# A change to a kernel

A Trainium2 kernel in raw Bass. Each change is traced through the code before it is run; then its result is given, and at the end why.

## The inputs

From the reference program:

~~~python
kernel_name = 'mk_early_fusion_embed_d1_tok_img768_r4_2223f8'
~~~

The reference program's inputs, by name, type and shape:

~~~text
x: float32 [32, 3, 84, 84]
x_txt: int32 [32, 128]
L0_tok_conv_w: float32 [192, 3, 16, 16]
L0_tok_conv_b: float32 [192]
L0_tok_pos_table: float32 [1024, 192]
L0_txt_turns: float32 [50257, 8]
L0_txt_poly_coeffs: float32 [8, 5, 192]
L0_txt_pos_table: float32 [512, 192]
L0_txt_ln_gamma: float32 [192]
L0_txt_ln_beta: float32 [192]
L0_attn_qkv_w: float32 [576, 192]
L0_attn_qkv_b: float32 [576]
L0_attn_proj_w: float32 [192, 192]
L0_attn_proj_b: float32 [192]
L0_ffn_Wg: float32 [3, 192]
L0_ffn_W1: float32 [3, 192, 768]
L0_ffn_b1: float32 [3, 768]
L0_ffn_W2: float32 [3, 768, 192]
L0_ffn_b2: float32 [3, 192]
~~~

## The kernel

This version passes the check below. Parts that the changes do not touch are left out, as marked.

~~~python
from contextlib import ExitStack
import numpy as np
import concourse.bass as bass
from concourse import mybir
ALU = mybir.AluOpType
ACT = mybir.ActivationFunctionType
F32 = mybir.dt.float32
BF16 = mybir.dt.bfloat16
I16 = mybir.dt.int16
I32 = mybir.dt.int32
AX = mybir.AxisListType.X
RMAX = bass.bass_isa.ReduceOp.max
P = 128
B, NI, NT = 32, 25, 128
N = NI + NT
T = B * N
IW = N - 32
ID = 32 - NI
C = 192
CK = (128, 64)
G = B // 4
NTILE = B + G
H, HD = 12, 16
HT = H // 4
RT = H + HT
E, FF = 3, 768
KI = 6
FT = FF // P
BIG = 3.0e38
# ... lines 30 to 34 left out
def ds(start, size):
    return bass.ds(start, size)
class Ctx:
    def __init__(self, nc, stack, dram):
        self.nc, self.stack, self.d = nc, stack, dram
    def sb(self, name, shape, dt=F32, stack=None):
        return (stack or self.stack).enter_context(self.nc.sbuf_tensor(name, shape, dt))
    def ps(self, name, shape, dt=F32, stack=None):
        return (stack or self.stack).enter_context(self.nc.psum_tensor(name, shape, dt))
    def sem(self, name):
        return self.stack.enter_context(self.nc.semaphore(name))
# ... lines 46 to 209 stand in the diff
def chained(eng, sem):
    seq = [0]
    def link(ins):
        seq[0] += 1
        ins.then_inc(sem, 1)
        eng.wait_ge(sem, seq[0])
    return link
# ... lines 217 to 223 left out
def quant_inputs(k, m):
    nc, d = k.nc, k.d
    xnT, ident, xqT, wqT = m["xnT"], m["ident"], m["xqT"], m["wqT"]
    with ExitStack() as st:
        sb = lambda n, s, t=F32: k.sb(n, s, t, st)
# ... lines 229 to 231 left out
        mm1, mm2 = sb("mm1", [P, 2]), sb("mm2", [P, 2])
# ... lines 233 to 242 left out
            def _(sp):
                for t, n in ((wc, "wc"), (wp, "wp"), (wd, "wd")):
                    sp.dma_start(t[:, :, :], d[n]).then_inc(in_w, 16)
                sp.dma_start(m["biasp"][:, :], d["biasp"]).then_inc(in_w, 16)
                sp.dma_start(m["biasd"][:, :], d["biasd"]).then_inc(in_w, 16)
                sp.wait_ge(in_w, 80)
            @block.gpsimd
            def _(pool):
                pool.wait_ge(xr, 1)
                pool.partition_all_reduce(mm2[:, :], mm1[:, :], P, RMAX).then_inc(xred, 1)
            @block.scalar
            def _(act):
                act.wait_ge(chmm, 1)
                act.activation(lng[:, :], cs[:, :], ACT.Ln).then_inc(lns, 1)
                act.activation(lnw[:, :], wmax[:, :], ACT.Ln).then_inc(lns, 1)
                act.wait_ge(cs_raw, 1)
                act.activation(cs[:, :], lng[:, :], ACT.Exp).then_inc(lns, 1)
# ... lines 260 to 342 left out
def range_h(k, m):
    nc = k.nc
    xqT, wqT = m["xqT"], m["wqT"]
    NCH, W = 24, T // 24
    with ExitStack() as st:
        sb = lambda n, s, t=F32: k.sb(n, s, t, st)
        top, low = sb("top", [P, 5, NCH]), sb("low", [P, 5, NCH])
        hm, mm1, mm2 = sb("hm", [P, 2, 5]), sb("hm1", [P, 2]), sb("hm2", [P, 2])
# ... lines 351 to 354 left out
            def _(pe):
                with pe.Fori(0, NCH // 2) as i:
                    for u in range(2):
                        pe.wait_ge(seen, i * 4 + 2 * u + 2)
                        for t in range(5):
                            for kt in range(2):
                                mm = pe.matmul(ph[:, u, t, 0:W], m["wdT"][:, kt, t * P:(t + 1) * P],
                                               xqT[:, kt, ds(i * (2 * W) + u * W, W)], start=(kt == 0), stop=(kt == 1))
                        mm.then_inc(prod, 1)
            @block.gpsimd
            def _(pool):
                pool.wait_ge(hr, 1)
                pool.partition_all_reduce(mm2[:, :], mm1[:, :], P, RMAX).then_inc(hred, 1)
# ... lines 368 to 387 left out
def quant_qkv(k, m):
    nc, d = k.nc, k.d
    xqT, xqI, wqT, qk, vt, vi = (m[x] for x in ("xqT", "xqI", "wqT", "qk", "vt", "vi"))
    NCH, W = B // 2, 2 * N
    with ExitStack() as st:
        sb = lambda n, s, t=F32: k.sb(n, s, t, st)
        qi = sb("qi", [P, 2, 3, W], I16)
        ones, diag, rows, ident = sb("ones_v", [P, P]), sb("diag_v", [P, 2, 3, P]), sb("rows_v", [P, 2, C]), m["ident"]
# ... lines 396 to 405 left out
        with nc.Block() as block:
# ... lines 407 to 427 left out
                def body(i, z):
                    pe.wait_ge(vrows, 2)
                    pe.wait_ge(v_scaled, i + 1)
                    v_product(z, lambda w, kt: xqT[:, kt, ds(i * W + w * N, NT)])
                    if not (isinstance(i, int) and i == NCH - 1):
                        q_product(i + 1)
# ... lines 434 to 438 left out
            def _(act):
                with act.Fori(0, NCH) as i:
                    for u in range(2):
                        act.wait_ge(q_prod, i * 2 + u + 1)
                        act.wait_ge(q_done, i * 2 + u + 1)
                        for t in range(3):
                            j = 3 * u + t
                            ins = act.activation(qi[:, u, t, :], pq[:, u, t, 0:W], ACT.Identity, scale=m["ap"][:, j:j + 1], bias=m["biasp"][:, j:j + 1])
                        ins.then_inc(q_int, 1)
            @block.vector
            def _(v):
# ... lines 450 to 455 left out
                for j, col in enumerate((m["ap"], m["biasp"])):
                    for t in range(3):
                        ins = v.tensor_scalar(diag[:, j, t, :], ident[:, :], col[:, 6 + t:7 + t], None, ALU.mult)
# ... lines 459 to 475 left out
                def v_shift(z, n):
                    v.wait_ge(v_scaled, n + 3)
                    v.tensor_tensor(v16[:, z, :, :], vf[:, z, :, :], both(1), ALU.add).then_inc(v_int, 1)
                def v_limit(z, n, out, scale):
                    v.wait_ge(v_int, n + 1)
                    v.tensor_scalar(out.rearrange("p w (h f) -> p (w h) f", f=32)[:, :, 0:HD],
                                    v16[:, z, :, :].rearrange("p w (h f) -> p (w h) f", f=HD), cap, scale, ALU.min, ALU.mult).then_inc(v_done, 1)
                def body(i, z):
                    q_limit(i, 0)
                    v_scale(z, i)
                    q_limit(i, 1)
                    v_shift(z, i)
                    v_limit(z, i, vt[:, ds(i * 2, 2), :], V_UNIT)
                chunks(v, body)
                v.wait_ge(unit_set, 4)
                for g in range(G // 2):
                    v_scale(g % 2, NCH + g)
# ... lines 493 to 507 stand in the diff
    def load(self, sp, n, u):
        self.free(sp, n, u)
        for j in range(4):
            r = slice(32 * j, 32 * j + 32)
            sp.dma_start(self.kb[r, u, :, j, :], self.m["qk"][r, n, HT:2 * HT, :]).then_inc(self.loaded[u], 16)
            if not self.placing:
                sp.dma_start(self.qb[r, u, :, j, :], self.m["qk"][r, n, 0:HT, IW:N]).then_inc(self.loaded[u], 16)
    def place(self, pool, n, u):
        self.free(pool, n, u)
        for j in range(4):
            r = slice(32 * j, 32 * j + 32)
            ins = pool.tensor_copy(self.qb[r, u, :, j, :], self.m["qk"][r, n, 0:HT, IW:N])
        ins.then_inc(self.placed, 1)
    def ready(self, pe, n, half, u):
        pe.wait_ge(self.loaded[u], (half + 1) * (64 if self.placing else 128))
        if self.placing:
            pe.wait_ge(self.placed, n + 1)
    def scores_at(self, pe, n, u, i, bank):
        qk = self.m["qk"]
        for w in range(3):
            t, j = divmod(3 * i + w, 4)
            lhs, rhs = (qk[:, n, t, 0:NT], self.kb[:, u, t, j, :]) if t < HT else \
                (self.qb[:, u, w, :, :].rearrange("p j n -> p (j n)"), qk[:, n, HT + w, :])
            mm = pe.matmul(bank[:, w * N:(w + 1) * N], lhs, rhs, start=True, stop=True)
        mm.then_inc(self.scored, 1)
def range_scores(k, m):
# ... lines 534 to 560 stand in the diff
                    for u in range(2):
# ... lines 562 to 567 stand in the diff
                        dst = vbd.rearrange("p (g c) t j f -> p g c t j f", c=4)[32 * j:32 * j + 32, :, c, :, j, :]
                        src = m["vi"].rearrange("p g (t j f) -> p g t j f", j=4, f=32)[32 * c:32 * c + 32, :, :, j, :]
# ... lines 570 to 600 stand in the diff
                v.tensor_scalar(mm1[:, :], mm1[:, :], con[:, 0:1], None, ALU.mult).then_inc(sr, 1)
                v.wait_ge(sred, 1)
# ... lines 603 to 625 left out
def attention(k, m):
    NB = RT // 3
    HALF = 8
# ... lines 629 to 635 stand in the diff
        oct_, pw = sb("octave", [P, RT, N], I16), sb("pow2", [P, RT, N], I16)
        ex, ph = sb("expo", [P, 2, RT, N]), sb("p_floor", [P, RT, N], I16)
        tot, inv, cap = sb("total", [P, RT]), sb("inv_total", [P, RT]), sb("top_weight", [P, RT])
# ... lines 639 to 642 left out
        banks, rem = k.ps("at_banks", [P, 3, 512], F32, st), k.ps("at_rem", [P, 2, 512], F32, st)
        pT, po = k.ps("at_pT", [P, 2, 1024], BF16, st), k.ps("at_out", [P, 512], F32, st)
        sem = lambda *names: (k.sem("at_" + y) for y in names)
        step_done, evicted, clipped, oct_done, pw_done, rem_done, sq_done = sem("step_done", "evicted", "clipped", "oct_done", "pw_done", "rem_done", "sq_done")
        e_done, tot_done, inv_done, hit_done, cap_done, w_done, ph_done, f_done = sem("e_done", "tot_done", "inv_done", "hit_done", "cap_done", "w_done", "ph_done", "f_done")
        pi_done, pt_done, pj_done, tr_done, ev_done, pv_done, out_done, vs_done = sem("pi_done", "pt_done", "pj_done", "tr_done", "ev_done", "pv_done", "out_done", "vs_done")
# ... lines 649 to 660 left out
        def first(n, count):
            return isinstance(n, int) and n < count
# ... lines 663 to 669 stand in the diff
                    for u in range(2):
                        s.load(sp, i * 2 + u, u)
            @block.tensor
            def _(pe):
                pe.wait_ge(step_done, 1)
                def scores(n, u, half, which):
                    for b in which:
                        if b == 0:
                            s.ready(pe, n, half, u)
                        if not (first(n, 1) and b < 3):
                            pe.wait_ge(evicted, n * NB + ROOM[b])
                        s.scores_at(pe, n, u, b, banks[:, b % 3, :])
                def body(i, kk):
                    y = batch(i, kk, 3)
                    if y is not None:
                        n, u, _ = y
                        for b in range(NB):
# ... lines 687 to 689 left out
                            if not (first(n, 1) and b < 2):
                                pe.wait_ge(ev_done, n * NB + b - 1)
# ... lines 692 to 702 left out
                    if y is not None:
# ... lines 704 to 706 left out
                        for b in range(NB):
                            if not (first(n, 1) and b < 2):
                                pe.wait_ge(sq_done, n * NB + b - 1)
                            tiles = lambda a: a[:, 3 * b:3 * b + 3, :].rearrange("p w n -> p (w n)")
                            out = rem[:, (u + b) % 2, 0:3 * N]
                            pe.matmul(out, identb[:, :], tiles(below), start=True, stop=False)
                            pe.matmul(out, step[:, :], tiles(oct_).bitcast(BF16), start=False, stop=True).then_inc(rem_done, 1)
# ... lines 714 to 716 left out
                    if y is not None:
                        n, u, _ = y
                        pe.wait_ge(ev_done, n * NB + NB)
# ... lines 720 to 723 left out
                        for t in range(HT):
                            lhs = vbd[:, n, t, :, :].rearrange("p j f -> p (j f)")
                            pe.matmul(po[:, t * N:t * N + NT], lhs, piT[:, t, :], start=(t == 0), stop=False, skip_group_check=True)
                            pe.matmul(po[:, t * N + NT:(t + 1) * N], lhs, pjT[:, t, ID:32], start=False, stop=False, skip_group_check=True)
                            for j in range(4):
                                h = 4 * t + j
                                mm = pe.matmul(po[32 * j:32 * j + 32, t * N:(t + 1) * N], vs[:, h * 32:h * 32 + 32], ptT[:, h, :],
# ... lines 731 to 739 stand in the diff
                    y = batch(i, kk, 3)
                    if y is not None:
# ... lines 742 to 744 left out
                        act.activation(vs[:, :], vt[:, n, :], ACT.Copy).then_inc(vs_done, 1)
                        for b in range(NB):
                            act.wait_ge(tr_done, n * NB + b + 1)
                            slot = (u + b) % 2
                            if b < NB - 1:
                                act.activation(ptT[:, 3 * b:3 * b + 3, 0:NT], pT[:, slot, 0:3 * P].rearrange("p (j n) -> p j n", n=P), ACT.Copy).then_inc(ev_done, 1)
                            else:
                                act.activation(ptT[:, :, NT:N], pT[:, slot, 0:3 * P].rearrange("p (h n) -> p h n", n=32)[:, :, ID:32], ACT.Copy)
                                act.activation(piT[:, :, :], pT[:, slot, 3 * P:6 * P].rearrange("p (j n) -> p j n", n=P), ACT.Copy).then_inc(ev_done, 1)
                    y = batch(i, kk, 1)
                    if y is not None:
# ... lines 756 to 759 left out
                        for b in range(NB):
                            act.wait_ge(rem_done, n * NB + b + 1)
                            act.activation(ex[:, u, 3 * b:3 * b + 3, :].rearrange("p w n -> p (w n)"), rem[:, (u + b) % 2, 0:3 * N], ACT.Square,
                                           bias=c(5)).then_inc(sq_done, 1)
                    y = batch(i, kk, 0)
                    if y is not None:
# ... lines 766 to 768 left out
                        for b in range(NB):
                            act.wait_ge(s.scored, n * NB + b + 1)
                            for w in range(3):
                                t = 3 * b + w
                                ins = act.activation(dist[:, t, :], banks[:, b % 3, w * N:(w + 1) * N], ACT.Relu,
                                                     scale=c(0), bias=rmax[:, n, t:t + 1])
# ... lines 775 to 782 left out
            def _(v):
                v.tensor_scalar(step[:, :], identb[:, :], c(1), -2.0 ** 118, ALU.mult, ALU.mult).then_inc(step_done, 1)
                halves = (slice(0, HALF), slice(HALF, RT))
                def body(i, kk):
# ... lines 787 to 848 left out
    Hres, ident, identb, qh, qo, qp = (m[x] for x in ("H", "ident", "identb", "qh", "qo", "qp"))
    CH = B // 2
    with ExitStack() as st:
        sb = lambda n, s, t=F32: k.sb(n, s, t, st)
# ... lines 853 to 855 left out
        row, brow, pad = sb("pj_row", [P, C]), sb("pj_brow", [P, C]), sb("pj_pad", [P, 2])
        mm = [sb(f"pj_mm{i}", [P, 2]) for i in range(4)]
# ... lines 858 to 860 left out
        pw, pr, py = k.ps("pj_pw", [P, 1024], BF16, st), k.ps("pj_pr", [P, 512], F32, st), k.ps("pj_py", [P, 4, 512], F32, st)
# ... lines 862 to 866 left out
            def _(sp):
                sp.dma_start(wraw[:, :, :], k.d["wproj"]).then_inc(loaded, 16)
                sp.dma_start(brow[:, :], k.d["projb"]).then_inc(loaded, 16)
                sp.dma_start(pad[:, :], k.d["pad"]).then_inc(loaded, 16)
            @block.gpsimd
            def _(pool):
                for i in range(2):
                    pool.wait_ge(red, i + 1)
                    pool.partition_all_reduce(mm[2 * i + 1][:, :], mm[2 * i][:, :], P, RMAX).then_inc(redd, 1)
# ... lines 876 to 943 left out
                def collect(slot, n, out):
                    v.wait_ge(y_acc, n + 1)
                    v.tensor_tensor(out, py[:, slot, 0:2 * C].rearrange("p (w c) -> p w c", c=C), both(row), ALU.mult).then_inc(y_mul, 1)
                    v.wait_ge(y_mul, n + 3)
                    v.tensor_tensor(out, out, both(brow), ALU.add).then_inc(y_out, 1)
# ... lines 949 to 964 left out
    stats, aggr, kept, passed = sem
# ... lines 966 to 977 left out
    d, Hres, ident = k.d, m["H"], m["ident"]
    xh, xl, w1h, w1l, w2h, w2l, sel, gw, gwi = (m[x] for x in ("xh", "xl", "w1h", "w1l", "w2h", "w2l", "sel", "gw", "gwi"))
    with ExitStack() as st:
        sb = lambda n, s, t=F32: k.sb(n, s, t, st)
        w1, w2, wg = sb("f_w1", [P, 2, E, FF]), sb("f_w2", [P, E, FT, C]), sb("f_wg", [P, 2, E])
        stat, mv4, mv = sb("f_stat", [P, 4, 6]), sb("f_mv4", [P, 4, 2]), sb("f_mv", [P, NTILE, 2])
        rstd, root, newt = sb("f_rstd", [P, NTILE]), sb("f_root", [P, NTILE]), sb("f_newt", [P, NTILE])
        xn = sb("f_xn", [P, 2, 4, C])
        sums, sumx, gp, ones = sb("f_sums", [P, 2, 2, B]), sb("f_sum", [P, 2, B]), sb("f_gp", [P, 2, E, B]), sb("f_ones", [P, P])
        lg, mx, tot, hit, one = sb("f_lg", [P, E, B]), sb("f_mx", [P, B]), sb("f_tot", [P, B]), sb("f_hit", [P, 2, B]), sb("f_one", [P, B])
        ptx, pim, pg = k.ps("f_ptx", [P, 2, 512], F32, st), k.ps("f_pim", [P, 2, 512], F32, st), k.ps("f_pg", [P, 512], F32, st)
        loaded, var, rooted, xn_done, xt_ps, xt_hi, xt_out, zeroed, gready, gps, eready, edone = (
            k.sem("f_" + x) for x in ("loaded", "var", "rooted", "xn_done", "xt_ps", "xt_hi", "xt_out", "zeroed", "gready", "gps", "eready", "edone"))
        w_hi, st_sems = k.sem("f_w_hi"), [k.sem("f_st" + x) for x in ("stats", "aggr", "kept", "passed")]
        text = lambda a, kt, g: a[0:CK[kt], kt, ds(g * (4 * N), 4 * N)].rearrange("p (v n) -> p v n", n=N)[:, :, 0:NT]
        image = lambda a, kt, g: a[0:CK[kt], kt, ds(g * (4 * N), 4 * N)].rearrange("p (v n) -> p v n", n=N)[:, :, NT:N]
        ptext = lambda kt: ptx[0:CK[kt], kt, :].rearrange("p (v n) -> p v n", n=P)
        pimage = lambda kt: pim[0:CK[kt], kt, 0:P].rearrange("p (v n) -> p v n", n=32)[:, :, ID:32]
# ... lines 996 to 998 left out
            def _(sp):
                sp.dma_start(w1[:, :, :, :], d["w1"]).then_inc(loaded, 16)
                sp.dma_start(w2[:, :, :, :], d["w2"]).then_inc(loaded, 16)
                sp.dma_start(wg[:, :, :], d["wg"]).then_inc(loaded, 16)
                sp.dma_start(m["b2"][:, :, :], d["b2"]).then_inc(loaded, 16)
                sp.dma_start(m["b2c"][:, :, :], d["b2c"]).then_inc(loaded, 16)
            @block.gpsimd
            def _(pool):
                pool.memset(xh[64:P, 1, :], 0.0).then_inc(zeroed, 1)
                pool.memset(xl[64:P, 1, :], 0.0).then_inc(zeroed, 1)
                pool.wait_ge(zeroed, 2)
                pool.memset(xh[64:65, 1, :], 1.0).then_inc(zeroed, 1)
# ... lines 1011 to 1095 left out
def newton(v, link, var, root, tmp, rstd):
    link(v.reciprocal(tmp, root))
    link(v.tensor_tensor(tmp, tmp, var, ALU.mult))
    link(v.tensor_tensor(tmp, tmp, root, ALU.add))
    link(v.tensor_scalar(tmp, tmp, 0.5, None, ALU.mult))
    link(v.reciprocal(rstd, tmp))
def experts(k, m):
    out, Hres = k.d["out"], m["H"]
    xh, xl, w1h, w1l, w2h, w2l, sel, gw, gwi, b2 = (m[x] for x in ("xh", "xl", "w1h", "w1l", "w2h", "w2l", "sel", "gw", "gwi", "b2"))
    with ExitStack() as st:
        sb = lambda n, s, t=F32: k.sb(n, s, t, st)
# ... lines 1107 to 1112 left out
        g_room, passed = k.sem("e_g_room"), k.sem("e_passed")
# ... lines 1114 to 1127 left out
        with k.nc.Block() as block:
# ... lines 1129 to 1187 left out
            def _(v):
# ... lines 1189 to 1196 left out
                def body(c, kk):
# ... lines 1198 to 1226 left out
def build(nc, d):
    with ExitStack() as stack:
# ... lines 1229 to 1231 left out
        m["ident"] = k.sb("ident", [P, P])
# ... lines 1233 to 1239 left out
        att2 = ExitStack()
        m["rmax"] = k.sb("rmax", [P, B, RT], F32, att2)
        m["vt"], m["vi"] = k.sb("vt", [P, B, 3 * P], BF16, att2), k.sb("vi", [P, G, 3 * P], BF16, att2)
        mid = ExitStack()
        with mid:
# ... lines 1245 to 1247 left out
            m["xnT"] = m["qkflat"][:, 0:4 * T].bitcast(F32).rearrange("p (t n) -> p t n", t=2)
            embed(k, m)
            quant_inputs(k, m)
            range_h(k, m)
# ... lines 1252 to 1257 stand in the diff
            project(k, m)
        m["xh"], m["xl"] = k.sb("xh", [P, 2, T], BF16), k.sb("xl", [P, 2, T], BF16)
        m["w1h"], m["w1l"] = k.sb("w1h", [P, 2, E, FF], BF16), k.sb("w1l", [P, 2, E, FF], BF16)
# ... lines 1261 to 1264 left out
def layout(i):
# ... lines 1266 to 1271 left out
    r["wimg"] = f["L0_tok_conv_w"].reshape(C, 768).T.reshape(KI, P, C).transpose(1, 0, 2)
    side = np.searchsorted(np.arange(1 / 32, 1.0, 1 / 32, dtype=np.float32), np.arange(0.0, 1.0 - 1e-6, 0.2, dtype=np.float32), side="right")
    pos = np.zeros((32, C), np.float32)
    pos[32 - NI:] = f["L0_tok_pos_table"][(side[:, None] * 32 + side).reshape(-1)]
    r["posimg"] = np.tile(pos, (4, 1))
    rows = lambda a: np.broadcast_to(a, (P, a.shape[-1]))
    r["convb"], r["gamma"], r["beta"] = rows(f["L0_tok_conv_b"]), rows(f["L0_txt_ln_gamma"]), rows(f["L0_txt_ln_beta"])
    r["postxt"] = f["L0_txt_pos_table"][:NT]
    cf = np.zeros((P, C), np.float32)
# ... lines 1281 to 1286 stand in the diff
    wc[:C] = qw.T
    r["wc"] = wc.reshape(2, P, 3 * C).transpose(1, 0, 2)
    wp, bp = np.zeros((3 * H, 32, C), np.float32), np.zeros((3 * H, 32), np.float32)
    wp[:, :HD], bp[:, :HD] = qw.reshape(3 * H, HD, C), qb.reshape(3 * H, HD)
# ... lines 1291 to 1321 left out
~~~

## The check

Each version is built for the chip and then run in the instruction-level simulator with its race detector on. The run must end, and the outputs must be finite and agree with the reference within bounds. A version can fail by a data race, a semaphore race, a deadlock, NaN or inf, wrong values, a read of memory that it has not written, or a refusal by the build. The simulator fills memory that was never written with NaN and refuses most reads of bytes that still belong to an earlier tile.

## Change 1, to the kernel above

~~~diff
--- before.py
+++ after.py
@@ -46,164 +46,213 @@
 def embed(k, m):
     nc, d = k.nc, k.d
     Hres, xnT, ident = m["H"], m["xnT"], m["ident"]
+    PIECES = 4
+    HALVES = 3
     with ExitStack() as st:
         sb = lambda n, s, t=F32: k.sb(n, s, t, st)
         patches, wimg = sb("patches", [P, KI, G * P]), sb("wimg", [P, KI, C])
         posimg, convb, postxt = sb("posimg", [P, C]), sb("convb", [P, C]), sb("postxt", [P, C])
         gamma, beta, coef = sb("gamma", [P, C]), sb("beta", [P, C]), sb("coef", [P, C])
-        ids, feat = sb("ids", [P, B], I32), sb("feat", [P, B, 64])
-        raw = sb("raw", [P, B, 8])
-        featT = sb("featT", [P, 4, P])
-        stat = sb("stat", [P, 4, 6])
-        mv4 = sb("mv4", [P, 4, 2])
-        mv, rstd, root, newt = sb("mv", [P, NTILE, 2]), sb("rstd", [P, NTILE]), sb("root", [P, NTILE]), sb("newt", [P, NTILE])
-        xn = sb("xn", [P, 2, 4, C])
-        pimg, ptr = k.ps("pimg", [P, 2, 512], F32, st), k.ps("ptr", [P, 2, 512], F32, st)
-        pemb = k.ps("pemb", [P, 2, 512], F32, st)
-        in_img, in_small, in_ids = k.sem("in_img"), k.sem("in_small"), k.sem("in_ids")
-        gathered = [k.sem(f"gathered{i}") for i in range(4)]
-        iden = k.sem("iden")
-        img_acc, img_out = k.sem("img_acc"), k.sem("img_out")
-        pows, featT_ps, featT_sb, emb_acc, emb_out = (k.sem(x) for x in ("pows", "featT_ps", "featT_sb", "emb_acc", "emb_out"))
-        lnv, lnroot, lnroot2, lnv2 = (k.sem(x) for x in ("lnv", "lnroot", "lnroot2", "lnv2"))
-        st1, st2 = ([k.sem(f"{x}{y}") for y in ("stats", "aggr", "kept", "passed")] for x in "ab")
-        xn_free, xn_done, xt_ps, xt_out = (k.sem(x) for x in ("xn_free", "xn_done", "xt_ps", "xt_out"))
+        ids, feat, raw = sb("ids", [P, B], I32), sb("feat", [P, B, 64]), sb("raw", [P, B, 8])
+        featT = sb("featT", [P, 2, 2 * P])
+        stat1, stat2 = sb("stat1", [P, 4, 6]), sb("stat2", [P, 5, 6])
+        mv1, mv2 = sb("mv1", [P, G, 4, 2]), sb("mv2", [P, G, 5, 2])
+        var1, var2, rstd1, rstd2, shift2, power = (sb(x, [P, G, 5]) for x in ("var1", "var2", "rstd1", "rstd2", "shift2", "power"))
+        scaled, xn = sb("scaled", [P, 4, C]), sb("xn", [P, 2, 5, C])
+        pimg, pfeat = k.ps("pimg", [P, 512], F32, st), k.ps("pfeat", [P, 512], F32, st)
+        pemb = k.ps("pemb", [P, HALVES, 512], F32, st)
+        ptext, pimage = k.ps("ptext", [P, 2, 512], F32, st), k.ps("pimage", [P, 512], F32, st)
+        in_ids, in_ident, in_emb, in_wimg, in_conv = (k.sem(x) for x in ("in_ids", "in_ident", "in_emb", "in_wimg", "in_conv"))
+        in_patch = [k.sem(f"in_patch{i}") for i in range(PIECES)]
+        gathered = [k.sem(f"gathered{i}") for i in range(G)]
+        img_acc, img_out, conv_ok = k.sem("img_acc"), k.sem("img_out"), k.sem("conv_ok")
+        feat_set, feat_sq, feat_ok, featT_ps, featT_sb, emb_acc = (k.sem(x) for x in ("feat_set", "feat_sq", "feat_ok", "featT_ps", "featT_sb", "emb_acc"))
+        power_set, stats1, aggr1, var1_ok, rstd1_ok, scaled_ok, h_ok = (
+            k.sem(x) for x in ("power_set", "stats1", "aggr1", "var1_ok", "rstd1_ok", "scaled_ok", "h_ok"))
+        stats2, aggr2, var2_ok, rstd2_ok, shift_ok, xn_ok, xt_ps, xt_out = (
+            k.sem(x) for x in ("stats2", "aggr2", "var2_ok", "rstd2_ok", "shift_ok", "xn_ok", "xt_ps", "xt_out"))
+        def emb_slot(g, half):
+            return (2 * g + half) % HALVES
+        def emb_tile(g, w):
+            return pemb[:, emb_slot(g, w // 2), (w % 2) * C:(w % 2 + 1) * C]
         with nc.Block() as block:
             @block.sync
             def _(sp):
                 sp.dma_start(ids[:, :], d["ids"]).then_inc(in_ids, 16)
-                sp.dma_start(wimg[:, :, :], d["wimg"]).then_inc(in_img, 16)
-                sp.dma_start(patches[:, :, :], d["patches"]).then_inc(in_img, 16)
-                for t, n in ((posimg, "posimg"), (convb, "convb"), (postxt, "postxt"), (gamma, "gamma"), (beta, "beta"), (coef, "coef")):
-                    sp.dma_start(t[:, :], d[n]).then_inc(in_small, 16)
+                sp.dma_start(ident[:, :], d["ident"]).then_inc(in_ident, 16)
+                for t, n in ((coef, "coef"), (postxt, "postxt"), (gamma, "gamma"), (beta, "beta")):
+                    sp.dma_start(t[:, :], d[n]).then_inc(in_emb, 16)
+                sp.dma_start(wimg[:, :, :], d["wimg"]).then_inc(in_wimg, 16)
+                for i in range(PIECES):
+                    cols = slice(i * G * P // PIECES, (i + 1) * G * P // PIECES)
+                    sp.dma_start(patches[:, :, cols], d["patches"][:, :, cols]).then_inc(in_patch[i], 16)
+                    if i == 0:
+                        for t, n in ((posimg, "posimg"), (convb, "convb")):
+                            sp.dma_start(t[:, :], d[n]).then_inc(in_conv, 16)
             @block.gpsimd
             def _(pool):
-                pool.memset(ident[:, :], 0.0).then_inc(iden, 1)
-                pool.wait_ge(iden, 1)
-                pool.affine_select(out=ident[:, :], in_=ident[:, :], compare_op=ALU.not_equal, fill=1.0,
-                                   base=0, pattern=[[-1, P]], channel_multiplier=1).then_inc(iden, 1)
                 pool.wait_ge(in_ids, 16)
-                for b in range(B):
-                    pool.indirect_dma_start(out=raw[:, b, :], out_offset=None, in_=d["turns"],
-                                            in_offset=bass.IndirectOffsetOnAxis(ap=ids[:, b:b + 1], axis=0)
-                                            ).then_inc(gathered[b // 8], 16)
+                def gather(g):
+                    for b in range(4 * g, 4 * g + 4):
+                        pool.indirect_dma_start(out=raw[:, b, :], out_offset=None, in_=d["turns"],
+                                                in_offset=bass.IndirectOffsetOnAxis(ap=ids[:, b:b + 1], axis=0)
+                                                ).then_inc(gathered[g], 16)
+                for g in range(3):
+                    gather(g)
+                for g in range(G):
+                    pool.wait_ge(power_set, 1)
+                    pool.wait_ge(aggr1, 4 * g + 4)
+                    pool.tensor_scalar(var1[:, g, 0:4], mv1[:, g, :, 1], 1e-12, None, ALU.add).then_inc(var1_ok, 1)
+                    pool.wait_ge(var1_ok, g + 1)
+                    pool.tensor_tensor(rstd1[:, g, 0:4], var1[:, g, 0:4], power[:, g, 0:4], ALU.pow).then_inc(rstd1_ok, 1)
+                    if g + 3 < G:
+                        gather(g + 3)
+                    pool.wait_ge(aggr2, 5 * g + 5)
+                    pool.tensor_scalar(var2[:, g, :], mv2[:, g, :, 1], 1e-5, None, ALU.add).then_inc(var2_ok, 1)
+                    pool.wait_ge(var2_ok, g + 1)
+                    pool.tensor_tensor(rstd2[:, g, :], var2[:, g, :], power[:, g, :], ALU.pow).then_inc(rstd2_ok, 1)
             @block.tensor
             def _(pe):
-                pe.sem_inc(featT_ps, 1)
-                pe.sem_inc(xt_ps, 2)
-                pe.wait_ge(in_img, 32)
+                pe.wait_ge(in_ident, 16)
+                pe.wait_ge(in_emb, 64)
+                def embedding(g):
+                    pe.wait_ge(feat_ok, g + 1)
+                    if g > 0:
+                        pe.wait_ge(featT_sb, g)
+                    for h in range(2):
+                        mm = pe.transpose(pfeat[:, h * P:(h + 1) * P], feat[:, 4 * g + 2 * h:4 * g + 2 * h + 2, :].rearrange("p b f -> p (b f)"), ident[:, :])
+                    mm.then_inc(featT_ps, 1)
+                    if g == 0:
+                        pe.wait_ge(in_wimg, 16)
+                    if g % (G // PIECES) == 0:
+                        pe.wait_ge(in_patch[g * PIECES // G], 16)
+                    if g > 0:
+                        pe.wait_ge(img_out, g)
+                    for kt in range(KI):
+                        mm = pe.matmul(pimg[:, 0:C], patches[:, kt, g * P:(g + 1) * P], wimg[:, kt, :], start=(kt == 0), stop=(kt == KI - 1))
+                    mm.then_inc(img_acc, 1)
+                    pe.wait_ge(featT_sb, g + 1)
+                    for half in range(2):
+                        before = 2 * g + half - HALVES
+                        if before >= 0:
+                            pe.wait_ge(scaled_ok, 2 * before + 2)
+                        for w in (2 * half, 2 * half + 1):
+                            v = w % 2
+                            pe.matmul(emb_tile(g, w), featT[64 * v:64 * v + 64, g % 2, half * P:(half + 1) * P], coef[64 * v:64 * v + 64, :], start=True, stop=False)
+                            mm = pe.matmul(emb_tile(g, w), ident[:, :], postxt[:, :], start=False, stop=True)
+                        mm.then_inc(emb_acc, 1)
+                def turn(g):
+                    pe.wait_ge(xn_ok, g + 1)
+                    if g > 0:
+                        pe.wait_ge(xt_out, g)
+                    for kt in range(2):
+                        for w in range(4):
+                            pe.transpose(ptext[0:CK[kt], kt, w * P:(w + 1) * P], xn[:, g % 2, w, kt * P:kt * P + CK[kt]], ident[:, :])
+                        mm = pe.transpose(pimage[0:CK[kt], kt * P:(kt + 1) * P], xn[:, g % 2, 4, kt * P:kt * P + CK[kt]], ident[:, :])
+                    mm.then_inc(xt_ps, 1)
+                embedding(0)
                 for g in range(G):
-                    if g >= 2:
-                        pe.wait_ge(img_out, g - 1)
-                    for kt in range(KI):
-                        mm = pe.matmul(pimg[:, g % 2, 0:C], patches[:, kt, ds(g * P, P)], wimg[:, kt, :],
-                                       start=(kt == 0), stop=(kt == KI - 1))
-                    mm.then_inc(img_acc, 1)
-                pe.wait_ge(iden, 2)
-                pe.wait_ge(in_small, 96)
-                with pe.Fori(0, G) as g:
-                    for u in range(2):
-                        pe.wait_ge(pows, g * 2 + u + 1)
-                        pe.wait_ge(featT_sb, g * 2 + u + 1)
-                        pe.transpose(ptr[:, u, 0:P], featT[:, 2 + u, :], ident[:, :]).then_inc(featT_ps, 1)
-                        pe.wait_ge(featT_sb, g * 2 + u + 2)
-                        pe.wait_ge(emb_out, g * 2 + u + 1)
-                        for v in range(2):
-                            mm = pe.matmul(pemb[:, v, 0:C], featT[64 * v:64 * v + 64, u, :],
-                                           coef[64 * v:64 * v + 64, :], start=True, stop=True)
-                        mm.then_inc(emb_acc, 1)
-                with pe.Fori(0, G) as g:
-                    pe.wait_ge(xn_done, g * 2 + 1)
-                    pe.wait_ge(xt_out, g * 4 + 4)
-                    for kt in range(2):
-                        for v in range(4):
-                            mm = pe.transpose(ptr[0:CK[kt], kt, ds(v * P, P)], xn[:, 0, v, kt * P:kt * P + CK[kt]], ident[:, :])
-                    mm.then_inc(xt_ps, 1)
-                    pe.wait_ge(xn_done, g * 2 + 2)
-                    for kt in range(2):
-                        mm = pe.transpose(pemb[0:CK[kt], kt, 0:P], xn[:, 1, 0, kt * P:kt * P + CK[kt]], ident[:, :])
-                    mm.then_inc(xt_ps, 1)
+                    if g + 1 < G:
+                        embedding(g + 1)
+                    if g > 0:
+                        turn(g - 1)
+                turn(G - 1)
             @block.scalar
             def _(act):
-                act.sem_inc(featT_sb, 1)
-                act.sem_inc(xt_out, 4)
-                with act.Fori(0, G) as g:
-                    for u in range(2):
-                        act.wait_ge(featT_ps, g * 2 + u + 2)
-                        act.activation(featT[:, u, :], ptr[:, u, 0:P], ACT.Copy).then_inc(featT_sb, 1)
-                act.wait_ge(lnv, 1)
-                act.activation(root[:, 0:B], mv[:, 0:B, 1], ACT.Sqrt).then_inc(lnroot, 1)
-                act.wait_ge(lnv2, 1)
-                act.activation(root[:, :], mv[:, :, 1], ACT.Sqrt).then_inc(lnroot2, 1)
-                with act.Fori(0, G) as g:
-                    act.wait_ge(xt_ps, g * 2 + 3)
+                def feature(g):
+                    act.wait_ge(featT_ps, g + 1)
+                    if g >= 2:
+                        act.wait_ge(emb_acc, 2 * g - 2)
+                    act.activation(featT[:, g % 2, :], pfeat[:, 0:2 * P], ACT.Copy).then_inc(featT_sb, 1)
+                def normalize(g):
+                    act.wait_ge(shift_ok, g + 1)
+                    if g >= 2:
+                        act.wait_ge(xt_ps, g - 1)
+                    for w in range(5):
+                        row = 4 * g + w if w < 4 else B + g
+                        ins = act.activation(xn[:, g % 2, w, :], Hres[:, row, :], ACT.Identity, scale=rstd2[:, g, w:w + 1], bias=shift2[:, g, w:w + 1])
+                    ins.then_inc(xn_ok, 1)
+                def collect(g):
+                    act.wait_ge(xt_ps, g + 1)
                     for kt in range(2):
-                        act.activation(
-                            xnT[0:CK[kt], kt, ds(g * 4 * N, 4 * N)].rearrange("p (v n) -> p v n", n=N)[:, :, 0:NT],
-                            ptr[0:CK[kt], kt, :].rearrange("p (v n) -> p v n", n=P), ACT.Copy).then_inc(xt_out, 1)
-                    act.wait_ge(xt_ps, g * 2 + 4)
-                    for kt in range(2):
-                        act.activation(
-                            xnT[0:CK[kt], kt, ds(g * 4 * N, 4 * N)].rearrange("p (v n) -> p v n", n=N)[:, :, NT:N],
-                            pemb[0:CK[kt], kt, 0:P].rearrange("p (v n) -> p v n", n=32)[:, :, ID:32], ACT.Copy).then_inc(xt_out, 1)
+                        cols = xnT[0:CK[kt], kt, g * 4 * N:(g + 1) * 4 * N].rearrange("p (v n) -> p v n", n=N)
+                        act.activation(cols[:, :, 0:NT], ptext[0:CK[kt], kt, :].rearrange("p (v n) -> p v n", n=P), ACT.Copy)
+                        ins = act.activation(cols[:, :, NT:N], pimage[0:CK[kt], kt * P:(kt + 1) * P].rearrange("p (v n) -> p v n", n=32)[:, :, ID:32], ACT.Copy)
+                    ins.then_inc(xt_out, 1)
+                feature(0)
+                for g in range(G):
+                    if g + 1 < G:
+                        feature(g + 1)
+                    if g > 0:
+                        normalize(g - 1)
+                    if g > 1:
+                        collect(g - 2)
+                normalize(G - 1)
+                collect(G - 2)
+                collect(G - 1)
             @block.vector
             def _(v):
-                link = chained(v, k.sem("embed_chain"))
-                link(v.memset(feat[:, :, :], 0.0))
-                link(v.memset(feat[:, :, 0:8], 1.0))
+                v.memset(feat[:, :, :], 0.0).then_inc(feat_set, 1)
+                v.wait_ge(feat_set, 1)
+                v.memset(feat[:, :, 0:8], 1.0).then_inc(feat_set, 1)
+                v.memset(power[:, :, :], -0.5).then_inc(power_set, 1)
                 v.memset(m["vt"][:, :, :], 0.0)
                 v.memset(m["vi"][:, :, :], 0.0)
-                v.wait_ge(in_small, 96)
-                link(v.tensor_tensor(convb[:, :], convb[:, :], posimg[:, :], ALU.add))
+                v.wait_ge(feat_set, 2)
+                def features(g):
+                    rows = slice(4 * g, 4 * g + 4)
+                    r, f = raw[:, rows, :], lambda p: feat[:, rows, 8 * p:8 * p + 8]
+                    v.wait_ge(gathered[g], 64)
+                    v.tensor_tensor(f(2), r, r, ALU.mult).then_inc(feat_sq, 1)
+                    v.tensor_copy(f(1), r)
+                    v.wait_ge(feat_sq, g + 1)
+                    v.tensor_tensor(f(3), f(2), r, ALU.mult)
+                    v.tensor_tensor(f(4), f(2), f(2), ALU.mult).then_inc(feat_ok, 1)
+                def statistics(g):
+                    for half in range(2):
+                        v.wait_ge(emb_acc, 2 * g + half + 1)
+                        for w in (2 * half, 2 * half + 1):
+                            v.bn_stats(stat1[:, w, :], emb_tile(g, w)).then_inc(stats1, 1)
+                    for w in range(4):
+                        v.wait_ge(stats1, 4 * g + w + 1)
+                        v.bn_aggr(mv1[:, g, w, :], stat1[:, w, :]).then_inc(aggr1, 1)
+                def image(g):
+                    v.wait_ge(img_acc, g + 1)
+                    v.tensor_tensor(Hres[:, B + g, :], pimg[:, 0:C], convb[:, :], ALU.add).then_inc(img_out, 1)
+                def statistics2(g):
+                    v.wait_ge(h_ok, 4 * g + 4)
+                    v.wait_ge(img_out, g + 1)
+                    for w in range(5):
+                        v.bn_stats(stat2[:, w, :], Hres[:, 4 * g + w if w < 4 else B + g, :]).then_inc(stats2, 1)
+                    for w in range(5):
+                        v.wait_ge(stats2, 5 * g + w + 1)
+                        v.bn_aggr(mv2[:, g, w, :], stat2[:, w, :]).then_inc(aggr2, 1)
+                def affine(g):
+                    v.wait_ge(rstd1_ok, g + 1)
+                    for w in range(4):
+                        v.scalar_tensor_tensor(scaled[:, w, :], emb_tile(g, w), mv1[:, g, w, 0:1], gamma[:, :], ALU.subtract, ALU.mult).then_inc(scaled_ok, 1)
+                    for w in range(4):
+                        v.wait_ge(scaled_ok, 4 * g + w + 1)
+                        v.scalar_tensor_tensor(Hres[:, 4 * g + w, :], scaled[:, w, :], rstd1[:, g, w:w + 1], beta[:, :], ALU.mult, ALU.add).then_inc(h_ok, 1)
+                def shift(g):
+                    v.wait_ge(rstd2_ok, g + 1)
+                    v.scalar_tensor_tensor(shift2[:, g, :], mv2[:, g, :, 0], -1.0, rstd2[:, g, :], ALU.mult, ALU.mult).then_inc(shift_ok, 1)
+                features(0)
+                v.wait_ge(in_conv, 32)
+                v.tensor_tensor(convb[:, :], convb[:, :], posimg[:, :], ALU.add).then_inc(conv_ok, 1)
+                v.wait_ge(conv_ok, 1)
                 for g in range(G):
-                    v.wait_ge(img_acc, g + 1)
-                    v.tensor_tensor(Hres[:, B + g, :], pimg[:, g % 2, 0:C], convb[:, :], ALU.add).then_inc(img_out, 1)
-                for i in range(4):
-                    v.wait_ge(gathered[i], 128)
-                r, f = raw[:, :, :], lambda p: feat[:, :, 8 * p:8 * p + 8]
-                link(v.tensor_copy(f(1), r))
-                link(v.tensor_tensor(f(2), r, r, ALU.mult))
-                v.tensor_tensor(f(3), f(2), r, ALU.mult)
-                link(v.tensor_tensor(f(4), f(2), f(2), ALU.mult))
-                pos2 = postxt[:, :].unsqueeze(1).to_broadcast([P, 2, C])
-                v.wait_ge(iden, 2)
-                v.sem_inc(emb_out, 1)
-                with v.Fori(0, G) as g:
-                    for u in range(2):
-                        v.wait_ge(featT_ps, g * 2 + u + 1)
-                        v.tensor_copy(featT[:, 2 + u, :], feat[:, ds(g * 4 + 2 * u, 2), :].rearrange("p b f -> p (b f)")).then_inc(pows, 1)
-                        v.wait_ge(emb_acc, g * 2 + u + 1)
-                        v.tensor_tensor(Hres[:, ds(g * 4 + 2 * u, 2), :], pemb[:, :, 0:C], pos2, ALU.add).then_inc(emb_out, 1)
-                v.wait_ge(emb_out, B // 2 + 1)
-                norm_stats(v, Hres, stat, mv4, mv, B // 4, st1)
-                def rsqrt(n, e, ready, rooted):
-                    v.tensor_scalar(mv[:, 0:n, 1], mv[:, 0:n, 1], e, None, ALU.add).then_inc(ready, 1)
-                    v.wait_ge(rooted, 1)
-                    newton(v, link, mv[:, 0:n, 1], root[:, 0:n], newt[:, 0:n], rstd[:, 0:n])
-                rsqrt(B, 1e-12, lnv, lnroot)
-                gb = gamma[:, :].unsqueeze(1).to_broadcast([P, 4, C])
-                bb = beta[:, :].unsqueeze(1).to_broadcast([P, 4, C])
-                ln_a, ln_b = k.sem("ln_a"), k.sem("ln_b")
-                with v.Fori(0, G) as g:
-                    for w in range(4):
-                        v.tensor_scalar(Hres[:, g * 4 + w, :], Hres[:, g * 4 + w, :], mv[:, g * 4 + w, 0:1],
-                                        rstd[:, ds(g * 4 + w, 1)], ALU.subtract, ALU.mult).then_inc(ln_a, 1)
-                    h4 = Hres[:, ds(g * 4, 4), :]
-                    v.wait_ge(ln_a, g * 4 + 4)
-                    v.tensor_tensor(h4, h4, gb, ALU.mult).then_inc(ln_b, 1)
-                    v.wait_ge(ln_b, g * 2 + 1)
-                    v.tensor_tensor(h4, h4, bb, ALU.add).then_inc(ln_b, 1)
-                v.wait_ge(ln_b, 2 * G)
-                norm_stats(v, Hres, stat, mv4, mv, NTILE // 4, st2)
-                rsqrt(NTILE, 1e-5, lnv2, lnroot2)
-                with v.Fori(0, G) as g:
-                    v.wait_ge(xt_ps, g * 2 + 2)
-                    for w in range(4):
-                        ins = v.tensor_scalar(xn[:, 0, w, :], Hres[:, g * 4 + w, :], mv[:, g * 4 + w, 0:1],
-                                              rstd[:, ds(g * 4 + w, 1)], ALU.subtract, ALU.mult)
-                    ins.then_inc(xn_done, 1)
-                    v.tensor_scalar(xn[:, 1, 0, :], Hres[:, g + B, :], mv[:, g + B, 0:1],
-                                    rstd[:, ds(g + B, 1)], ALU.subtract, ALU.mult).then_inc(xn_done, 1)
+                    if g + 1 < G:
+                        features(g + 1)
+                    statistics(g)
+                    image(g)
+                    if g > 0:
+                        statistics2(g - 1)
+                    affine(g)
+                    if g > 0:
+                        shift(g - 1)
+                statistics2(G - 1)
+                shift(G - 1)
 def wait_apart(eng, sem, value, passed):
     eng.wait_ge(sem, value)
     eng.sem_inc(passed, 1)
@@ -493,15 +542,11 @@
                     v_shift(g % 2, NCH + g)
                     v_limit(g % 2, NCH + g, vi[:, 2 * g:2 * g + 2, :], unit[:, 0:1])
 class Stage:
-    def __init__(self, k, sb, m, name, placing):
+    def __init__(self, k, m, name, placing):
         self.m, self.placing = m, placing
-        self.kb, self.qb = sb(name + "_kb", [P, 2, HT, 4, N], BF16), sb(name + "_qb", [P, 2, HT, 4, 32], BF16)
+        self.kb, self.qb = m["kb"], m["qb"]
         self.loaded = [k.sem(f"{name}_loaded{i}") for i in range(2)]
-        self.placed, self.zeroed, self.scored = k.sem(name + "_placed"), k.sem(name + "_zeroed"), k.sem(name + "_scored")
-    def clear(self, pool):
-        pool.memset(self.kb[:, :, :, :, :], 0.0).then_inc(self.zeroed, 1)
-        pool.memset(self.qb[:, :, :, :, :], 0.0).then_inc(self.zeroed, 1)
-        pool.wait_ge(self.zeroed, 2)
+        self.placed, self.scored = k.sem(name + "_placed"), k.sem(name + "_scored")
     def free(self, eng, n, u):
         if not (isinstance(n, int) and n < 2):
             eng.wait_ge(self.scored, (n - 1) * (RT // 3))
@@ -534,27 +579,34 @@
     NB = RT // 3
     with ExitStack() as st:
         sb = lambda n, s, t=F32: k.sb(n, s, t, st)
-        s = Stage(k, sb, m, "rs", True)
-        low = sb("score_low", [P, B, RT])
+        s = Stage(k, m, "rs", True)
+        low, copy, spent = sb("score_low", [P, B]), sb("score_copy", [P, 2, RT, N]), sb("score_spent", [P, 2, RT * N], BF16)
         rmax, con = m["rmax"], m["con"]
         mm1, mm2 = sb("sm1", [P, 2]), sb("sm2", [P, 2])
         banks = k.ps("rs_banks", [P, NB, 512], F32, st)
-        reduced, bank_used, sr, sred, vbd_zero = (k.sem(x) for x in ("rs_reduced", "rs_bank_used", "rs_r", "rs_red", "vbd_zero"))
+        cleared, kept, topped, lowered, sr, sred, vbd_zero = (
+            k.sem(x) for x in ("rs_cleared", "rs_kept", "rs_topped", "rs_lowered", "rs_r", "rs_red", "vbd_zero"))
         vbd = m["vbd"]
+        def pairs(eng, body):
+            for u in range(2):
+                body(u, u)
+            with eng.Fori(1, B // 2) as i:
+                for u in range(2):
+                    body(i * 2 + u, u)
+        def early(n, count):
+            return isinstance(n, int) and n < count
         with k.nc.Block() as block:
             @block.gpsimd
             def _(pool):
-                s.clear(pool)
-                s.place(pool, 0, 0)
-                s.place(pool, 1, 1)
-                with pool.Fori(1, B // 2) as i:
-                    for u in range(2):
-                        s.place(pool, i * 2 + u, u)
+                pool.memset(m["qb"][:, :, :, :, :], 0.0).then_inc(cleared, 1)
+                pool.memset(m["kb"][:, 1, :, :, :], 0.0).then_inc(cleared, 1)
+                pool.wait_ge(cleared, 3)
+                pairs(pool, lambda n, u: s.place(pool, n, u))
                 pool.wait_ge(sr, 1)
                 pool.partition_all_reduce(mm2[:, :], mm1[:, :], P, RMAX).then_inc(sred, 1)
             @block.sync
             def _(sp):
-                sp.wait_ge(s.zeroed, 2)
+                sp.wait_ge(cleared, 3)
                 s.load(sp, 0, 0)
                 s.load(sp, 1, 1)
                 with sp.Fori(1, B // 2) as i:
@@ -562,6 +614,14 @@
                         s.load(sp, i * 2 + u, u)
             @block.scalar
             def _(act):
+                def body(n, u):
+                    for b in range(NB):
+                        act.wait_ge(s.scored, n * NB + b + 1)
+                        if b == 0 and not early(n, 2):
+                            act.wait_ge(topped, n - 1)
+                            act.wait_ge(lowered, n - 1)
+                        act.activation(copy[:, u, 3 * b:3 * b + 3, :].rearrange("p w n -> p (w n)"), banks[:, b, 0:3 * N], ACT.Copy).then_inc(kept, 1)
+                pairs(act, body)
                 act.wait_ge(vbd_zero, 1)
                 for c in range(4):
                     for j in range(4):
@@ -570,31 +630,34 @@
                         act.activation(dst, src, ACT.Copy)
             @block.tensor
             def _(pe):
-                with pe.Fori(0, B // 2) as i:
+                def body(n, half, u):
+                    s.ready(pe, n, half, u)
+                    for b in range(NB):
+                        if not early(n, 1):
+                            pe.wait_ge(kept, (n - 1) * NB + b + 1)
+                        s.scores_at(pe, n, u, b, banks[:, b, :])
+                for u in range(2):
+                    body(u, 0, u)
+                with pe.Fori(1, B // 2) as i:
                     for u in range(2):
-                        n = i * 2 + u
-                        s.ready(pe, n, i, u)
-                        for b in range(NB):
-                            pe.wait_ge(bank_used, n * NB + b + 1)
-                            s.scores_at(pe, n, u, b, banks[:, b, :])
+                        body(i * 2 + u, i, u)
             @block.vector
             def _(v):
                 link = chained(v, k.sem("rs_chain"))
-                v.sem_inc(bank_used, NB)
+                v.memset(m["kb"][:, 0, :, :, :], 0.0).then_inc(cleared, 1)
                 v.memset(vbd[:, :, :, :, :], 0.0).then_inc(vbd_zero, 1)
                 with v.Fori(0, B // 2) as i:
                     for u in range(2):
                         n = i * 2 + u
-                        for b in range(NB):
-                            tiles = banks[:, b, 0:3 * N].rearrange("p (w n) -> p w n", n=N)
-                            v.wait_ge(s.scored, n * NB + b + 1)
-                            v.tensor_reduce(rmax[:, n, 3 * b:3 * b + 3], tiles, AX, ALU.max).then_inc(reduced, 1)
-                            v.tensor_reduce(low[:, n, 3 * b:3 * b + 3], tiles, AX, ALU.min).then_inc(bank_used, 1)
-                v.wait_ge(reduced, B * NB)
-                v.wait_ge(bank_used, (B + 1) * NB)
+                        v.wait_ge(kept, n * NB + NB)
+                        v.tensor_reduce(rmax[:, n, :], copy[:, u, :, :], AX, ALU.max).then_inc(topped, 1)
+                        v.tensor_scalar(spent[:, u, :], copy[:, u, :, :].rearrange("p t n -> p (t n)"), 1.0, BIG, ALU.mult, ALU.min,
+                                        accum_out=low[:, ds(n, 1)]).then_inc(lowered, 1)
+                v.wait_ge(topped, B)
+                v.wait_ge(lowered, B)
                 flat = lambda x: x[:, :, :].rearrange("p b t -> p (b t)")
                 link(v.tensor_reduce(mm1[:, 0:1], flat(rmax), AX, ALU.max))
-                link(v.tensor_reduce(mm1[:, 1:2], flat(low), AX, ALU.min, negate=True))
+                link(v.tensor_reduce(mm1[:, 1:2], low[:, :], AX, ALU.min, negate=True))
                 qh, qa = m["qh"], m["qa"]
                 link(v.tensor_tensor(con[:, 0:1], qh[:, 0:1], qh[:, 0:1], ALU.mult))
                 link(v.tensor_scalar(con[:, 0:1], con[:, 0:1], HD ** -0.5, None, ALU.mult))
@@ -629,7 +692,7 @@
     ROOM = (-1, 0, -2, 1, 2)
     with ExitStack() as st:
         sb = lambda n, s, t=F32: k.sb(n, s, t, st)
-        s = Stage(k, sb, m, "at", False)
+        s = Stage(k, m, "at", False)
         qk, vt, vbd, con, rmax, identb = (m[x] for x in ("qk", "vt", "vbd", "con", "rmax", "identb"))
         c = lambda i: con[:, i:i + 1]
         dist, below = sb("distance", [P, RT, N], I16), sb("below", [P, RT, N], BF16)
@@ -663,7 +726,6 @@
         with k.nc.Block() as block:
             @block.sync
             def _(sp):
-                sp.wait_ge(s.zeroed, 2)
                 s.load(sp, 0, 0)
                 s.load(sp, 1, 1)
                 with sp.Fori(1, B // 2) as i:
@@ -731,9 +793,6 @@
                                                start=False, stop=(h == H - 1), skip_group_check=True)
                         mm.then_inc(pv_done, 1)
                 steps(pe, body)
-            @block.gpsimd
-            def _(pool):
-                s.clear(pool)
             @block.scalar
             def _(act):
                 def body(i, kk):
@@ -1252,6 +1311,7 @@
             quant_qkv(k, m)
         with att:
             m["vbd"] = k.sb("vbd", [P, B, HT, 4, 32], BF16, att2)
+            m["kb"], m["qb"] = k.sb("kb", [P, 2, HT, 4, N], BF16, att2), k.sb("qb", [P, 2, HT, 4, 32], BF16, att2)
             range_scores(k, m)
             attention(k, m)
             att2.close()
@@ -1281,6 +1341,7 @@
     cf[0:40] = cf[64:104] = f["L0_txt_poly_coeffs"].transpose(1, 0, 2).reshape(40, C)
     r["coef"] = cf
     r["ids"] = f["x_txt"].T
+    r["ident"] = np.eye(P, dtype=np.float32)
     r["turns"] = f["L0_txt_turns"]
     qw, qb = f["L0_attn_qkv_w"], f["L0_attn_qkv_b"]
     wc = np.zeros((2 * P, 3 * C), np.float32)
~~~

### Trace

**Step 1. Hunks, in order.**
1. `embed` is rewritten: new buffers (`featT`, `stat1/2`, `mv1/2`, `var*`, `rstd*`, `shift2`, `power`, `scaled`, `xn`), PSUM `pimg`, `pfeat`, `pemb` x3, `ptext` x2, `pimage`, and all new semaphores. `ident` now arrives by DMA.
2. `Stage` loses its own `kb`/`qb`, `zeroed` and `clear`.
3. `range_scores` gains `copy`, `spent` and a smaller `low`. ScalarE evacuates the banks and VectorE reduces from SBUF.
4. `attention` drops its clear and the SP wait on it.
5. `build` allocates `m["kb"]`, `m["qb"]` in `att2`.
6. `layout` adds `r["ident"]`.

**Step 2. Space.** Embed PSUM is 1+1+3+2+1 = 8 banks, exactly the eight there are. `rs_banks` is still 5. Embed SBUF grows by about 5 KiB (`scaled` 3072 B, `xn` +1536 B, small ones). `copy` is 2·15·153·4 = 18360 B and `spent` 9180 B, but `attention`, under the same outer buffers, holds `ex` at 18360 B plus five I16/BF16 tiles of 4590 B and more. The totals cannot be formed from the printed lines.

**Step 3. First writers of inputs.** PE waits `in_ident` 16 and `in_emb` 64, all four DMAs of it. VectorE reads `gamma` and `beta` with no wait of its own. Are they loaded? `affine` follows `statistics`, which waits `emb_acc`, which PE raises only after `in_emb` 64, so the load is ordered. `convb`/`posimg` have `in_conv` 32. Patches: G = 8, PIECES = 4, 256 columns each; at g = 0, 2, 4, 6 PE waits pieces 0 to 3, and odd g stays in the piece already waited. `power` is gated by `power_set`. The declaration of the new DRAM `ident` from `layout` is in left-out lines.

**Step 4. Features.** The two `feat` memsets are separated by `feat_set` 1, and `feat_set` 2 is awaited before features. `f(2)` raises `feat_sq`, awaited at g+1 before `f(3)` and `f(4)` read it. `gathered[g]` counts four DMAs to 64 on its own semaphore, and only the full count is waited. `feat_ok` sits on `f(4)`, the last in VectorE's strict FIFO. After transposing, partition 64v+f of half h is row 4g+2h+v; `embedding` uses v = w % 2 and half = w // 2, the same row.

**Step 5. `pemb` rotation.** Slot is (2g+half) % 3. For half number q, PE waits `scaled_ok` ≥ 2(q-3)+2. q = 3 (g=1, half 1): before = 0, wait 2, tiles 0 and 1 of group 0 scaled. q = 15: before = 12, wait 26, through tile 25. `affine`'s first loop is the last reader of a slot, so nothing reads it later.

Two tiles share a bank, each group with its own `start=True`: does the second clear the first? The first has had `stop=True` and takes no further add, and the PSUM page of the Trainium skill says only bits are cleared, not data. Different row tiles in one bank: v=0 uses rows 0–63, v=1 rows 64–127, but the full 128-row `ident` matmul stands between them and conflicts with both, while matmuls stay in program order.

**Step 6. Other PSUM and ring buffers.** `pfeat` for g waits `featT_sb` ≥ g; `pimg` waits `img_out` ≥ g; `ptext`/`pimage` wait `xt_out` ≥ g, raised on ScalarE's last copy. `featT[g%2]` is rewritten after `emb_acc` ≥ 2g-2, the full count of group g-2. `xn[g%2]` is rewritten after `xt_ps` ≥ g-1, meaning `turn(g-2)`. Each count matches the last user.

**Step 7. Statistics and same-engine hazards on VectorE.** A read of a just-written value needs a wait. `bn_aggr` waits `stats1` per w. `mv1` in `affine` comes after `rstd1_ok`, which Pool raises after `aggr1` 4g+4. `scaled` is awaited by `scaled_ok`. `statistics2` waits `h_ok` and `img_out`. `shift` reads `mv2` after `rstd2_ok`, behind `aggr2`. Reuse: `stat1` is rewritten at g+1 after `affine(g)` saw `rstd1_ok`; `stat2` after `shift(g-1)`; `scaled` after `statistics2(g)` saw `h_ok`. All are covered.

Pool's `var1` to `rstd1` passes through `var1_ok`, with operands in SBUF. Whether `ALU.pow` is accepted in a Pool `tensor_tensor`, the Trainium skill does not say; this remains a residual risk.

**Step 8. Deadlock, run by hand.** PE: emb0, emb1, emb2, turn0, emb3, turn1. VectorE g=0: features1, stats0, image0, affine0. emb1 half 1 needs `scaled_ok` 2, which affine0 gives once Pool has seen `aggr1` 4. emb2 half 1 (before=2) needs `scaled_ok` 6, from affine1; that needs `rstd1_ok` 2, and Pool first waits `aggr2` 5. VectorE g=1 issues statistics2(0) before affine(1), so Pool advances.

turn0 needs `xn_ok` 1: ScalarE does feature2, then normalize0 on `shift_ok` 1, issued after affine1. ScalarE's feature3 needs emb3's transposes, which follow turn0 and not a later normalize. features3 needs `gathered[3]`, issued by Pool at g=0 after `rstd1`. Middle trip g=4: PE emb5, turn3; VectorE features5 needs gather 5, issued at Pool g=2. turn3 needs `xt_out` 3, from collect2, which ScalarE issues in its trip g=4. Tail: normalize7, collect6, collect7 against turn6, turn7; normalize7 needs `xt_ps` 6, from turn5. No cycle.

**Step 9. Values.** (x-mean)·gamma·rstd+beta is the old affine. `normalize` gives rstd2·H - mean·rstd2. `postxt` is added through an identity matmul, the same sum. `xnT` columns go through the same rearranges, `ID:32` included.

**Step 10. Clears.** `cleared` gets two Pool increments and one VectorE one; both waiters ask 3, the full sum, so no subset meets it. kb[:,0], kb[:,1] and all of `qb` are thereby written. Removed clear in `attention`: are zeros still there? `load` and `place` write only kb[r,u,:,j,:] and qb[r,u,:,j,:] with r of j, identical in both stages, so the off-diagonal blocks stay zero, under the same names in `att2`. The functions use separate `nc.Block`s.

**Step 11. `range_scores` loop.** PE for n=1, bank b waits `kept` b+1; n=31 waits 150+b+1. ScalarE at n=2 waits `topped` 1 and `lowered` 1 before overwriting copy[0]. VectorE waits `kept` 5n+5, 160 at the end. The final waits are B = 32 on both, then `link` reads.

Does `low` hold the minimum? `ALU.mult, ALU.min, accum_out` with 1.0 and BIG gives the row minimum if the accumulator folds by the second operator; the seed BIG is harmless. The fold rule is not in the Trainium skill, but an op1 of min with BIG fits only that use. `low` is F32; only the discarded `spent` is BF16. `low[:, :]` then covers all rows.

**Step 12. Weighing.** No fault was followed to failure. The riskiest new access is `attention` reading `kb`/`qb` zeros it no longer writes, closed by `pool.wait_ge(cleared, 3)` and `sp.wait_ge(cleared, 3)` with unchanged write positions. Residual doubts are `pow` on Pool, the accumulator's fold and unseen space or semaphore totals. The forecast is that the version should pass.

Verdict before the run: it passes the check (chance of passing: 80 in 100).

### Result

The version failed with a data race.

~~~text
PsumBankConflict: PSUM bank conflict (core 0): PE WRITE(pemb) and the earlier PE WRITE(pemb) both use PSUM bank 2, partitions 0-31, and nothing orders them: the earlier instruction is PE instruction #9 and engine PE is only synchronized with PE instructions through #2. PSUM collision: two Tensor Engine matmuls from different row tiles (stationary operands at SBUF partitions 0 and 64, tiling mode 64x128) write the same PSUM bank quadrant (partitions 0-127 and 0-127) without ordering. The PE array runs different row tiles of one tiling mode concurrently; on trn2 this is NRT error 1004 (PSUM_COLLISION) at 4 or more fp32 columns per matmul and silently wrong sums at 1-2 columns.
Prior Instruction I-252 :  PE Matmult wait:S[featT_sb]>=1 out=[dt.float32@pemb_set:[[1536, 128], [1, 192]]] in=[dt.float32@coef_set:[[192, 64], [1, 192]], dt.float32@featT_set:[[512, 64], [1, 128]]] start_tensor_calc=True stop_tensor_calc=False tile_size=(64, 128) tile_position=(0, 0) 
Current Instruction I-254 :  PE Matmult out=[dt.float32@pemb_set+192:[[1536, 128], [1, 192]]] in=[dt.float32@coef_set+12288:[[192, 64], [1, 192]], dt.float32@featT_set+32768:[[512, 64], [1, 128]]] start_tensor_calc=True stop_tensor_calc=False tile_size=(64, 128) tile_position=(64, 0) 
~~~

## Trying a fix

The message names two PE matmuls, I-252 and I-254, writing `pemb` bank 2 from stationary partitions 0 and 64. In `embedding(0)`, half 0, `v = w % 2` sends w=0 to row tile 0, columns from 0, and w=1 to row tile 64, columns from 192, while `emb_tile` gives both one bank. PE is known finished only through #2, the transposes behind `featT_sb`; six image matmuls follow, then #9. The identity matmul between the two supplies no completion wait, so step 5's reliance on it is wrong. The former kernel indexed `pemb` by `v`. A repair must keep one row tile per bank occupancy, because all eight banks are taken. Swapping the middle two gathered rows makes row tile v hold w=2v and 2v+1, so half and row tile coincide and every count stands. The printed `turn` transposes read all 128 partitions.

~~~diff
--- before.py
+++ after.py
@@ -95,5 +95,5 @@
                 def gather(g):
                     for b in range(4 * g, 4 * g + 4):
-                        pool.indirect_dma_start(out=raw[:, b, :], out_offset=None, in_=d["turns"],
+                        pool.indirect_dma_start(out=raw[:, 4 * g + 2 * (b % 2) + (b % 4) // 2, :], out_offset=None, in_=d["turns"],
                                                 in_offset=bass.IndirectOffsetOnAxis(ap=ids[:, b:b + 1], axis=0)
                                                 ).then_inc(gathered[g], 16)
@@ -138,6 +138,6 @@
                             pe.wait_ge(scaled_ok, 2 * before + 2)
                         for w in (2 * half, 2 * half + 1):
-                            v = w % 2
-                            pe.matmul(emb_tile(g, w), featT[64 * v:64 * v + 64, g % 2, half * P:(half + 1) * P], coef[64 * v:64 * v + 64, :], start=True, stop=False)
+                            v, h = divmod(w, 2)
+                            pe.matmul(emb_tile(g, w), featT[64 * v:64 * v + 64, g % 2, h * P:(h + 1) * P], coef[64 * v:64 * v + 64, :], start=True, stop=False)
                             mm = pe.matmul(emb_tile(g, w), ident[:, :], postxt[:, :], start=False, stop=True)
                         mm.then_inc(emb_acc, 1)
~~~

Slot 2h+v now holds row 2v+h, and the matmul reads exactly that slot, so values are unchanged. Each bank gets one row tile until `scaled_ok` shows its earlier matmuls complete through `emb_acc`; only then can the other tile enter. No space, semaphore or count changes. The risk is a later fault hidden by this early stop, such as `pow` on Pool, the minimum accumulator or a left-out line, which keeps the odds moderate. Chance of passing: 70 in 100.

The patched version passed the check.

The pass confirms the diagnosis and raises no second fault; the patched version was not run on a chip. It cures the fault: each occupancy of a `pemb` bank has one row tile, with no added wait and nothing given up. "A repair must keep one row tile per bank occupancy" is too strong: a completion wait between the row tiles, or full-row matmuls, would also do. No other printed place needs mending.

## Why change 1 failed

The deciding rule is in the PSUM page of the Trainium skill: different row tiles may not write one bank at the same time, and software must order them. Each matmul here writes 192 fp32 columns, and at four or more a collision on a chip is error 1004. Whether the intervening full-row matmul would separate the pair on a chip was not tried. Before the change, `pemb[:, v, 0:C]` gave each row half its own bank.

The trace in hindsight. Step 5 raised the right question and closed it wrongly: "the full 128-row `ident` matmul stands between them and conflicts with both, while matmuls stay in program order." Issue order was taken as ordering of the PSUM writes. Matmuls do start and complete in program order, but different row tiles of one tiling mode run concurrently, and the specific warning that software must synchronize them should have ruled. No printed line makes PE wait between the two, and the removed `pemb[:, v, 0:C]` showed the bank separation being given up. Step 12 then called the zeros of `kb`/`qb` the riskiest new access, when it was the shared bank that step 5 had passed.

Step 5's "Slot is (2g+half) % 3" and its waits recount correctly: q = 3 asks 2, q = 15 asks 26. The patched version keeps them, and the order of step 8 with them. Step 7's doubt about `pow` on Pool and step 11's about the accumulator's fold stand in lines the patch leaves alone; the patched version passes in the simulator with both.

When a change makes matmuls from different row tiles of one tiling mode write one PSUM bank in the same partition quadrant, look for a wait on the completion of the earlier one or an explicit drain, for separate banks, or for a regrouping that puts both in one row tile; a full-row matmul issued between them was not accepted as ordering here.
